# A change to a kernel

A Trainium2 kernel in raw Bass. Each change is traced through the code before it is run; then its result is given, and at the end why.

## The inputs

From the reference program:

~~~python
kernel_name = 'mk_cond_resid_d4_seqx_r4_4a1b00'
~~~

The reference program's inputs, by name, type and shape:

~~~text
x: float32 [64, 64, 1024]
itok_B_0_7: int32 [64]
itok_B_0_15: int32 [64]
itok_B_4_50: int32 [64]
itok_B_0_23: int32 [64]
L0_cond_W: float32 [1024, 1024]
L0_cond_Wr: float32 [8, 1024]
L0_cond_A: float32 [8, 16, 1024]
L0_cond_B: float32 [8, 1024, 16]
L1_cond_weights: float32 [16, 64, 64]
L2_cond_A: float32 [64, 1024, 16]
L2_cond_B: float32 [64, 16, 1024]
L3_cond_W: float32 [1024, 1024]
L3_cond_b: float32 [1024]
L3_cond_lora_As: float32 [32, 1024, 16]
L3_cond_lora_Bs: float32 [32, 16, 1024]
~~~

## The kernel

This version passes the check below. Lines that stand in the diff are not repeated here, as marked.

~~~python
import numpy as np
import concourse.bass as bass
from concourse import mybir
from contextlib import ExitStack
P = 128
TOKENS = 128
HALF = 512
def done(t):
    return t + 1
def at(i, n):
    return isinstance(i, int) and i == n
def wait(engine, sem, value):
    if isinstance(value, int) and value <= 0:
        return
    engine.wait_ge(sem, value)
class Piece:
    def __init__(self, shared, width, start, end):
        self.x = slice(start, end)
        lead = shared if start == 0 else 0
        self.own = slice(lead, lead + end - start)
        self.bank = slice(0, lead + end - start)
        self.w = slice(0 if start == 0 else shared + start, shared + end)
def cut(shared, width, edges):
    return [Piece(shared, width, a, b) for a, b in zip(edges, edges[1:])]
class Chain:
    def __init__(self, engine, sem, n):
        self.engine, self.sem, self.n, self.at = engine, sem, n, 0
    def begin(self, t):
        self.t, self.at = t, 0
    def link(self, instruction):
        self.at += 1
        assert self.at <= self.n
        instruction.then_inc(self.sem, 1)
        self.engine.wait_ge(self.sem, self.t * self.n + self.at)
def build(nc, x, W0, A0, Wr, B0, Wc, A2, B2, W3, bias3, A3, B3, lang_ids, ids, out):
    F32, F32R, I32, U32 = mybir.dt.float32, mybir.dt.float32r, mybir.dt.int32, mybir.dt.uint32
    ACT = mybir.ActivationFunctionType
    ALU = mybir.AluOpType
    TILES = x.shape[0]
    KB = W0.shape[1]
    D = W0.shape[2]
    RANK = B2.shape[3]
    EXPERTS = Wr.shape[2]
    ER = EXPERTS * RANK
    BT = TOKENS // Wc.shape[1]
    TB = Wc.shape[1]
    BR = BT * RANK
    BANDS = P // BR
    HL = ER + EXPERTS
    HALVES = D // HALF
    D3W = 2 * BR
    PIECES0 = cut(HL, D, (0, 256, 640, D))
    PIECES3 = cut(D3W, D, (0, 320, 672, D))
    KH = KB // HALVES
    LANG_BIAS, SCALE0, SCALE3 = 5.0, 2.0, 2.0
    STAGES = 4
    CH_W0, CH_B0, CH_W3, CHUNKS = 0, KB, KB + 1, 2 * KB + 1
    LANG, COND, AD2, AD3 = range(4)
    ctx = ExitStack()
    with ctx:
        def sb(name, shape, dt=F32):
            return ctx.enter_context(nc.sbuf_tensor(name, shape, dt))
        def pair(name, shape):
            return [sb(f"{name}_hi", shape, F32R), sb(f"{name}_lo", shape, F32R)]
        stage_ctx = ExitStack()
        stage = [stage_ctx.enter_context(nc.sbuf_tensor(f"stage{s}", [P, D], F32)) for s in range(STAGES)]
        stage_ctx.close()
        x3 = pair("x3", [P, KB, TOKENS])
        up3 = sb("up3", [P, D], F32R)
        outb = sb("outb", [P, D])
        w0 = pair("w0", [P, KB, HL + D])
        b0 = pair("b0", [P, D])
        w3 = [sb("w3_hi", [P, KB, D3W + D], F32R),
              sb("w3_lo", [P, KB, D], F32R)]
        d3 = w3[0][:, :, 0:D3W].rearrange("p k (c b r) -> p k c b r", c=2, b=BT)
# ... lines 76 to 87 stand in the diff
        ident = sb("ident", [P, P])
# ... lines 89 to 102 stand in the diff
        hgT = pair("hgT", [P, TOKENS])
        lg = sb("lg", [P, EXPERTS])
        top = sb("top", [P, 8])
        topi = sb("topi", [P, 8], U32)
        topf = sb("topf", [P, 2])
        gdiff = sb("gdiff", [P, 1])
        gexp = sb("gexp", [P, 1])
        gden = sb("gden", [P, 1])
        grec = sb("grec", [P, 1])
        gw = sb("gw", [P, 2])
        gsel = sb("gsel", [P, 2, EXPERTS])
        gates = sb("gates", [P, EXPERTS])
        def bank(name):
            return ctx.enter_context(nc.psum_tensor(name, [P, HALF], F32))
        ps_x1 = [bank(f"ps_x1_{n}") for n in range(len(PIECES0))]
        ps_x23 = [bank(f"ps_x23_{h}") for h in range(HALVES)]
        ps_out = [bank(f"ps_out_{n}") for n in range(len(PIECES3))]
        ps_hl, ps_d3 = ps_x1[0], ps_out[0]
        ps_h2, ps_h3T, ps_hgT = ps_x1[1], ps_x1[1], ps_out[1]
        hi, lo = 0, 1
        def sem(name):
            return ctx.enter_context(nc.semaphore(name))
        def sems(name, n=HALVES):
            return [sem(f"{name}{h}") for h in range(n)]
        ld_x, ld_mix, ld_d2, ld_up2, ld_d3, ld_up3 = map(sem, ("ld_x", "ld_mix", "ld_d2", "ld_up2", "ld_d3", "ld_up3"))
        ld_ids, ld_lang, ld_bias, ld_a0, ld_wr = map(sem, ("ld_ids", "ld_lang", "ld_bias", "ld_a0", "ld_wr"))
        ld_stage = [sem(f"ld_stage{s}") for s in range(STAGES)]
        st_out = sem("st_out")
# ... lines 131 to 147 stand in the diff
            with engine.Fori(2, TILES - 1) as i:
                step(i, True, True, True)
            step(TILES - 1, True, True, False)
            step(TILES, False, True, False)
        block = ctx.enter_context(nc.Block())
        @block.sync
        def _(sp):
            ids_at = ids_sb[:, :].rearrange("o (w t b) -> o w t b", w=3, b=BT)
            def load_x(t):
                wait(sp, dve_x, done(t - 1))
# ... lines 158 to 183 stand in the diff
                sp.dma_start(stage[n % STAGES][:, :], src).then_inc(ld_stage[n % STAGES], 16)
            load_x(0)
            sp.dma_start(upraw[:, :].rearrange("p (k e) -> p k e", k=KB), A0).then_inc(ld_a0, 16)
            sp.dma_start(wrraw[:, :, :], Wr).then_inc(ld_wr, 16)
            for n in range(STAGES):
                load_chunk(n)
            sp.dma_start(ids_sb[:, :], ids[None, :]).then_inc(ld_ids, 16)
            sp.dma_start(lang_sb[:, :], lang_ids[None, :].to_broadcast([P, TILES * BT])).then_inc(ld_lang, 16)
            for n in range(STAGES, CH_W3):
                load_chunk(n)
            load_x(1)
# ... lines 195 to 222 stand in the diff
                    load_down(i + 1, AD3, d3raw, A3, dve_d3, ld_d3)
                if back:
                    for made in dve_out:
                        wait(sp, made, done(i - 1))
                    sp.dma_start(out[i - 1], outb[:, :]).then_inc(st_out, 16)
            for i in (0, 1):
                step(i, True, i > 0, True)
            with sp.Fori(2, TILES - 2) as i:
                step(i, True, True, True)
            step(TILES - 2, True, True, True)
            step(TILES - 1, True, True, False)
            step(TILES, False, True, False)
            wait(sp, st_out, 16 * TILES)
        @block.gpsimd
        def _(pool):
            chain = Chain(pool, pool_const, CONSTS)
            chain.begin(0)
            chain.link(nc.gpsimd.memset(ident[:, :], 0.0))
            chain.link(nc.gpsimd.affine_select(out=ident[:, :], in_=ident[:, :], compare_op=ALU.not_equal, fill=1.0, base=0,
                                               pattern=[[-1, P]], channel_multiplier=1))
# ... lines 243 to 254 stand in the diff
                s = stage[n % STAGES]
                wait(pool, ld_stage[n % STAGES], 16 * (n // STAGES + 1))
                nc.gpsimd.tensor_tensor(out=s[:, own], in0=s[:, own], in1=ident[:, :], op=ALU.add).then_inc(pool_w, 1)
            def mix_identity(t):
                wait(pool, ld_mix, 16 * BT * done(t))
                wait(pool, pe_x2[1], done(t - 1))
                nc.gpsimd.tensor_tensor(out=mix[:, :], in0=mixraw[:, :], in1=ident[:, :], op=ALU.add).then_inc(pool_mix, 1)
            for k in range(KB):
                add_identity(CH_W0 + k)
            mix_identity(0)
            for k in range(STAGES):
                add_identity(CH_W3 + k)
            mix_identity(1)
            for k in range(STAGES, KB):
                add_identity(CH_W3 + k)
            with pool.Fori(2, TILES) as t:
                mix_identity(t)
        @block.scalar
        def _(act):
            def round_to(dst, src):
                return nc.scalar.activation(dst, src, ACT.Copy)
            def chunk_hi(n):
                if n == CH_B0:
                    wait(act, ld_stage[n % STAGES], 16 * (n // STAGES + 1))
                else:
                    wait(act, pool_w, n + 1 if n < CH_B0 else n)
                dst = w0[hi][:, n, HL:] if n < CH_B0 else b0[hi][:, :] if n == CH_B0 else w3[hi][:, n - CH_W3, D3W:]
                round_to(dst, stage[n % STAGES][:, :]).then_inc(act_w, 1)
            def x_hi(t):
# ... lines 284 to 303 stand in the diff
            wait(act, ld_wr, 16)
            round_to(w0[hi][:, :, ER:HL], wrraw[:, :, :]).then_inc(act_w0d, 1)
            for n in range(CH_W0, CH_W3):
                chunk_hi(n)
            def step(i, front, back, more):
# ... lines 309 to 327 stand in the diff
                        round_to(x3[hi][:, h * KH:(h + 1) * KH, :], ps_x23[h][:, :].rearrange("p (k t) -> p k t", k=KH)).then_inc(act_x3[h], 1)
# ... lines 329 to 357 stand in the diff
            def rest(dst, src, rounded):
                return nc.vector.tensor_tensor(out=dst, in0=src, in1=rounded.bitcast(F32), op=ALU.subtract)
            def chunk_lo(n):
                wait(dve, act_w, n + 1)
                src = stage[n % STAGES][:, :]
                if n < CH_B0:
                    i = rest(w0[lo][:, n, HL:], src, w0[hi][:, n, HL:])
                elif n == CH_B0:
                    i = rest(b0[lo][:, :], src, b0[hi][:, :])
                else:
                    i = rest(w3[lo][:, n - CH_W3, :], src, w3[hi][:, n - CH_W3, D3W:])
                i.then_inc(dve_w, 1)
# ... lines 370 to 389 stand in the diff
                chain.begin(t)
                chain.link(nc.vector.tensor_scalar(hpart[:, :], ps_d3[:, BR:2 * BR], SCALE3, None, ALU.mult))
                for b in range(BT):
# ... lines 393 to 401 stand in the diff
                chain.begin(t)
                chain.link(nc.vector.tensor_tensor(out=lg[:, :], in0=ps_hl[:, ER:HL], in1=rbias[:, t, :], op=ALU.add))
                meanwhile()
                chain.link(nc.vector.max(top[:, :], lg[:, :]))
                nc.vector.tensor_tensor(out=gdiff[:, :], in0=top[:, 1:2], in1=top[:, 0:1], op=ALU.subtract).then_inc(dve_diff, 1)
                chain.link(nc.vector.max_index(topi[:, :], top[:, :], lg[:, :]))
                chain.link(nc.vector.tensor_copy(topf[:, :], topi[:, 0:2]))
                wait(dve, act_exp, done(t))
                chain.link(nc.vector.tensor_scalar(gden[:, :], gexp[:, :], 1.0, None, ALU.add))
                chain.link(nc.vector.reciprocal(grec[:, :], gden[:, :]))
                chain.link(nc.vector.tensor_scalar(gw[:, 0:1], grec[:, :], SCALE0, None, ALU.mult))
                chain.link(nc.vector.tensor_scalar(gw[:, 1:2], gexp[:, :], gw[:, 0:1], None, ALU.mult))
                for j in range(2):
                    chain.link(nc.vector.tensor_scalar(gsel[:, j, :], iota_e[:, :], topf[:, j:j + 1], gw[:, j:j + 1],
                                                       ALU.is_equal, ALU.mult))
                chain.link(nc.vector.tensor_tensor(out=gates[:, :], in0=gsel[:, 0, :], in1=gsel[:, 1, :], op=ALU.add))
                nc.vector.tensor_tensor(out=hg[:, :, :], in0=ps_hl[:, 0:ER].rearrange("p (e r) -> p e r", r=RANK),
# ... lines 419 to 425 stand in the diff
            rest(w0[lo][:, :, 0:ER], upraw[:, :].rearrange("p (k e) -> p k e", k=KB), w0[hi][:, :, 0:ER])
            rest(w0[lo][:, :, ER:HL], wrraw[:, :, :], w0[hi][:, :, ER:HL]).then_inc(dve_w0d, 1)
            for n in range(CH_W0, CH_W0 + 2):
# ... lines 429 to 436 stand in the diff
                setup.link(nc.vector.tensor_copy(lang_f[rows, :], lang_at[rows, b, :]))
            setup.link(nc.vector.tensor_tensor(out=rbias[:, :, :], in0=lang_f[:, :, None].to_broadcast([P, TILES, EXPERTS]),
                                               in1=iota_e[:, None, :].to_broadcast([P, TILES, EXPERTS]), op=ALU.is_equal))
            setup.link(nc.vector.tensor_scalar(rbias[:, :, :], rbias[:, :, :], LANG_BIAS, None, ALU.mult))
            for n in range(CH_W0 + 2, CH_W3):
# ... lines 442 to 456 stand in the diff
                        own = slice(h * KH, (h + 1) * KH)
                        rest(x3[lo][:, own, :], ps_x23[h][:, :].rearrange("p (k t) -> p k t", k=KH), x3[hi][:, own, :]).then_inc(dve_x3[h], 1)
# ... lines 459 to 479 stand in the diff
                        nc.vector.tensor_tensor(out=outb[:, piece.x], in0=ps_out[n][:, piece.own], in1=bias_row[:, piece.x],
                                                op=ALU.add).then_inc(dve_out[n], 1)
            steps(dve, step)
        @block.tensor
        def _(pe):
            PASSES = ((hi, hi), (hi, lo), (lo, hi))
            def layer0(f, n, ks):
                piece = PIECES0[n]
                for k in ks:
                    for m, (a, c) in enumerate(PASSES):
                        last = nc.tensor.matmul(ps_x1[n][:, piece.bank], xT[a][:, k, :], w0[c][:, k, piece.w],
                                                start=k == 0 and m == 0, stop=k == KB - 1 and m == len(PASSES) - 1)
                return last
            def layer3(b, n):
                piece = PIECES3[n]
                wait(pe, dve_out[n], done(b - 1))
                for k in range(KB):
                    if at(b, 0) and n == 0:
                        wait(pe, dve_w, CH_W3 + k + 1)
                    for m, (a, c) in enumerate(PASSES):
                        bank, w = (piece.bank, piece.w) if c == hi else (piece.own, piece.x)
                        last = nc.tensor.matmul(ps_out[n][:, bank], x3[a][:, k, :], w3[c][:, k, w],
                                                start=k == 0 and m == 0, stop=k == KB - 1 and m == len(PASSES) - 1)
                return last
            wait(pe, pool_const, CONSTS)
            wait(pe, dve_w0d, 1)
            def step(i, front, back, more):
                f, b = i, 0 if at(i, 1) else i - 1
                if front:
                    wait(pe, dve_x, done(f))
                    wait(pe, act_x1[0], done(f - 1))
                    wait(pe, dve_hg, done(f - 1))
                if at(i, 0):
                    for k in range(KB):
                        wait(pe, dve_w, CH_W0 + k + 1)
                        for n in range(len(PIECES0)):
                            last = layer0(f, n, (k,))
                            if n == 0 and k == KB - 1:
                                last.then_inc(pe_hl, 1)
                    last.then_inc(pe_xT, 1)
                elif front:
                    layer0(f, 0, range(KB)).then_inc(pe_hl, 1)
                if back:
                    wait(pe, dve_h2T, done(b))
                    wait(pe, dve_up2, done(b))
                    for h in range(HALVES):
                        for k in range(KH):
                            last = nc.tensor.matmul(ps_x23[h][:, k * TOKENS:(k + 1) * TOKENS],
                                                    up2[:, (h * KH + k) * P:(h * KH + k + 1) * P], h2T[:, :],
                                                    start=False, stop=k == KH - 1, skip_group_check=True)
                        last.then_inc(pe_x3[h], 1)
                if front and back:
                    for n in (1, 2):
                        wait(pe, act_x1[n], done(f - 1))
                        layer0(f, n, range(KH) if n == 2 else range(KB))
                if front:
                    wait(pe, dve_hg, done(f))
                    wait(pe, dve_out[1], done(i - 2))
                    nc.tensor.transpose(ps_hgT[:, 0:TOKENS], hg[:, :, :].rearrange("p e r -> p (e r)"), ident[:, :]).then_inc(pe_hgT, 1)
                    if back:
                        layer0(f, 2, range(KH, KB)).then_inc(pe_xT, 1)
                    wait(pe, dve_hgT, done(f))
                    if at(f, 0):
                        wait(pe, dve_w, CH_B0 + 1)
                    for n, piece in enumerate(PIECES0):
                        for m, (a, c) in enumerate(PASSES):
                            last = nc.tensor.matmul(ps_x1[n][:, piece.own], hgT[a][:, :], b0[c][:, piece.x],
                                                    start=False, stop=m == len(PASSES) - 1, skip_group_check=True)
                        last.then_inc(pe_x1[n], 1)
                if back:
                    for h in range(HALVES):
                        wait(pe, dve_x3[h], done(b))
                    wait(pe, dve_d3, done(b))
                    layer3(b, 0).then_inc(pe_d3, 1)
                    layer3(b, 1)
                if front:
                    for n in range(len(PIECES0)):
# ... lines 557 to 570 stand in the diff
                    layer3(b, 2)
                    wait(pe, act_h3T, done(b))
                    wait(pe, dve_up3, done(b))
                    for n, piece in enumerate(PIECES3):
                        nc.tensor.matmul(ps_out[n][:, piece.own], h3T[:, :], up3[:, piece.x],
# ... lines 576 to 586 stand in the diff
           L1_cond_weights, L2_cond_A, L2_cond_B, L3_cond_W, L3_cond_b, L3_cond_lora_As, L3_cond_lora_Bs):
    import concourse.bacc as bacc
    from concourse.bass_utils import run_bass_kernel_spmd
    def a(v):
        return np.asarray(v)
    def contiguous(v):
        return np.ascontiguousarray(v)
    B, S, D = x.shape
    KB, TILES = D // P, B * S // TOKENS
    def by_block(m):
        m = a(m)
        m = m.reshape(m.shape[:-2] + (KB, P, m.shape[-1]))
        return contiguous(np.swapaxes(m, -3, -2))
    E, R, _ = L0_cond_A.shape
    arrays = {
        "x": by_block(np.swapaxes(a(x).reshape(TILES, TOKENS, D), 1, 2)),
        "w0": by_block(a(L0_cond_W).T),
        "a0": by_block(a(L0_cond_A).reshape(E * R, D).T),
        "wr": by_block(a(L0_cond_Wr).T),
        "b0": contiguous(a(L0_cond_B).transpose(0, 2, 1).reshape(E * R, D)),
        "wc": contiguous(a(L1_cond_weights)),
        "a2": contiguous(a(L2_cond_A).transpose(0, 2, 1)),
        "b2": by_block(a(L2_cond_B).transpose(0, 2, 1)),
        "w3": by_block(a(L3_cond_W).T),
        "bias3": contiguous(a(L3_cond_b)),
        "a3": by_block(a(L3_cond_lora_As)),
        "b3": contiguous(a(L3_cond_lora_Bs)),
        "lang_ids": contiguous(a(itok_B_0_7)),
        "ids": np.concatenate([a(itok_B_0_15), a(itok_B_4_50), a(itok_B_0_23)]),
    }
    nc = bacc.Bacc("TRN2", target_bir_lowering=False, num_devices=1)
    args = [nc.dram_tensor(n, v.shape, mybir.dt.from_np(v.dtype), kind="ExternalInput").ap() for n, v in arrays.items()]
    out = nc.dram_tensor("out", (TILES, TOKENS, D), mybir.dt.float32, kind="ExternalOutput").ap()
    build(nc, *args, out)
    r = run_bass_kernel_spmd(nc, [arrays], core_ids=[0])
    return r.results[0]["out"].reshape(B, S, D)
~~~

## The check

Each version is built for the chip and then run in the instruction-level simulator with its race detector on. The run must end, and the outputs must be finite and agree with the reference within bounds. A version can fail by a data race, a semaphore race, a deadlock, NaN or inf, wrong values, a read of memory that it has not written, or a refusal by the build. The simulator fills memory that was never written with NaN and refuses most reads of bytes that still belong to an earlier tile.

## Change 1, to the kernel above

~~~diff
--- before.py
+++ after.py
@@ -76,12 +76,15 @@
         bias_row = sb("bias_row", [P, D])
         xraw = sb("xraw", [P, KB, TOKENS])
         xT = pair("xT", [P, KB, TOKENS])
-        x12 = sb("x12", [P, D])
+        with nc.sbuf_tensor("x1", [P, D], F32) as x1:
+            pass
+        x2 = pair("x2", [P, D])
         upraw = sb("upraw", [P, D])
+        up2raw, up3raw = upraw[0:BR, :], upraw[BR:2 * BR, :]
         up2 = sb("up2", [P, D], F32R)
         d2raw = sb("d2raw", [P, BT, KB, RANK])
         d3raw = sb("d3raw", [P, BT, KB, RANK])
-        d2 = sb("d2", [P, KB, BT, BANDS, RANK])
+        d2 = sb("d2", [P, KB, 2, BT, RANK], F32R)
         mixraw = sb("mixraw", [P, P])
         mix = sb("mix", [P, P])
         wrraw = sb("wrraw", [P, KB, EXPERTS])
@@ -89,14 +92,13 @@
         ids_sb = sb("ids_sb", [1, 3 * TILES * BT], I32)
         lang_sb = sb("lang_sb", [P, TILES * BT], I32)
         lang_f = sb("lang_f", [P, TILES])
-        part_no = sb("part_no", [P, 1], I32)
-        h_sign = sb("h_sign", [P, 1])
-        band_sign = sb("band_sign", [P, 1])
+        own_batch = sb("own_batch", [BR, BT, TB])
         iota_e = sb("iota_e", [P, EXPERTS])
         rbias = sb("rbias", [P, TILES, EXPERTS])
         hpart = sb("hpart", [P, BR])
         hsum = sb("hsum", [P, BT, RANK])
-        hstack = sb("hstack", [P, BT, BANDS, RANK], F32R)
+        hstack = sb("hstack", [P, BANDS, BT, RANK], F32R)
+        h2 = sb("h2", [BR, TOKENS])
         h2T = sb("h2T", [P, TOKENS], F32R)
         h3T = sb("h3T", [P, TOKENS], F32R)
         hg = sb("hg", [P, EXPERTS, RANK])
@@ -131,17 +133,18 @@
         pe_hl, pe_xT, pe_hgT, pe_d2, pe_d3, pe_h3T = map(sem, ("pe_hl", "pe_xT", "pe_hgT", "pe_d2", "pe_d3", "pe_h3T"))
         pe_x2, pe_x3 = map(sems, ("pe_x2", "pe_x3"))
         pe_x1, pe_out = sems("pe_x1", len(PIECES0)), sems("pe_out", len(PIECES3))
-        act_w, act_w0d, act_x, act_exp, act_d2, act_up2, act_d3, act_up3, act_hgT, act_h2T, act_h3T = map(
-            sem, ("act_w", "act_w0d", "act_x", "act_exp", "act_d2", "act_up2", "act_d3", "act_up3", "act_hgT", "act_h2T", "act_h3T"))
+        act_w, act_w0d, act_x, act_exp, act_d2, act_up2, act_d3, act_up3, act_hgT, act_fold, act_h2T, act_h3T = map(
+            sem, ("act_w", "act_w0d", "act_x", "act_exp", "act_d2", "act_up2", "act_d3", "act_up3", "act_hgT", "act_fold", "act_h2T", "act_h3T"))
         act_x2, act_x3 = map(sems, ("act_x2", "act_x3"))
         act_x1 = sems("act_x1", len(PIECES0))
-        dve_w, dve_w0d, dve_x, dve_diff, dve_hg, dve_up2, dve_d3, dve_up3, dve_hgT, dve_h2T, dve_h3 = map(
-            sem, ("dve_w", "dve_w0d", "dve_x", "dve_diff", "dve_hg", "dve_up2", "dve_d3", "dve_up3", "dve_hgT", "dve_h2T", "dve_h3"))
-        dve_x3 = sems("dve_x3")
+        dve_w, dve_w0d, dve_x, dve_diff, dve_hg, dve_up2, dve_d3, dve_up3, dve_hgT, dve_d2, dve_own, dve_h2T, dve_h3 = map(
+            sem, ("dve_w", "dve_w0d", "dve_x", "dve_diff", "dve_hg", "dve_up2", "dve_d3", "dve_up3", "dve_hgT", "dve_d2", "dve_own", "dve_h2T", "dve_h3"))
+        dve_x2, dve_x3 = map(sems, ("dve_x2", "dve_x3"))
         dve_out = sems("dve_out", len(PIECES3))
         pool_const, pool_w, pool_mix = map(sem, ("pool_const", "pool_w", "pool_mix"))
-        ch_setup, ch_gate, ch_h3 = map(sem, ("ch_setup", "ch_gate", "ch_h3"))
-        CONSTS = 10
+        ch_setup, ch_gate, ch_h2, ch_h3 = map(sem, ("ch_setup", "ch_gate", "ch_h2", "ch_h3"))
+        EARLY = CH_W3 + 4
+        CONSTS = 8
         def steps(engine, step):
             for i in (0, 1):
                 step(i, True, i > 0, True)
@@ -158,26 +161,17 @@
                 sp.dma_start(xraw[:, :, :], x[t]).then_inc(ld_x, 16)
             def index(which, t, b, n):
                 return sp.value_load(ids_at[0:1, which - 1, t, b:b + 1], min_val=0, max_val=n - 1)
-            def load_mix(t):
-                wait(sp, pool_mix, done(t - 1))
-                for b in range(BT):
-                    own = slice(b * TB, (b + 1) * TB)
-                    sp.dma_start(mixraw[own, own], Wc[index(COND, t, b, Wc.shape[0])]).then_inc(ld_mix, 16)
-            def load_down(t, which, raw, table, free, arrived):
+            def load_chosen(t, which, table, into, free, arrived):
+                chosen = [index(which, t, b, table.shape[0]) for b in range(BT)]
                 wait(sp, free, done(t - 1))
                 for b in range(BT):
-                    sp.dma_start(raw[:, b, :, :], table[index(which, t, b, table.shape[0])]).then_inc(arrived, 16)
-            def load_up(t, which, table, arrived):
-                for b in range(BT):
-                    src = table[index(which, t, b, table.shape[0])]
-                    sp.dma_start(upraw[b * P // BT:(b + 1) * P // BT, :],
-                                 src[None, :, :].to_broadcast([BANDS, RANK, D])).then_inc(arrived, 16)
-            def load_up2(t):
-                wait(sp, dve_up3, done(t - 1))
-                load_up(t, AD2, A2, ld_up2)
-            def load_up3(t):
-                wait(sp, dve_up2, done(t))
-                load_up(t, AD3, B3, ld_up3)
+                    sp.dma_start(into(b), table[chosen[b]]).then_inc(arrived, 16)
+            def load_mix(t):
+                load_chosen(t, COND, Wc, lambda b: mixraw[b * TB:(b + 1) * TB, b * TB:(b + 1) * TB], pool_mix, ld_mix)
+            def load_down(t, which, raw, table, free, arrived):
+                load_chosen(t, which, table, lambda b: raw[:, b, :, :], free, arrived)
+            def load_up(t, which, raw, table, free, arrived):
+                load_chosen(t, which, table, lambda b: raw[b * RANK:(b + 1) * RANK, :], free, arrived)
             def load_chunk(n):
                 wait(sp, dve_w, n - STAGES + 1)
                 src = W0[:, n] if n < CH_B0 else B0 if n == CH_B0 else W3[:, n - CH_W3]
@@ -195,28 +189,24 @@
             wait(sp, ld_ids, 16)
             wait(sp, pool_const, CONSTS)
             load_mix(0)
-            load_down(0, AD2, d2raw, B2, act_d2, ld_d2)
+            load_down(0, AD2, d2raw, B2, dve_d2, ld_d2)
+            wait(sp, dve_w0d, 1)
+            load_up(0, AD2, up2raw, A2, dve_up2, ld_up2)
             load_down(0, AD3, d3raw, A3, dve_d3, ld_d3)
-            wait(sp, dve_w0d, 1)
-            load_up2(0)
             for n in range(CH_W3, CH_W3 + STAGES):
                 load_chunk(n)
+            sp.dma_start(bias_row[:, :], bias3[None, :].to_broadcast([P, D])).then_inc(ld_bias, 16)
             def step(i, front, back, more):
-                if front and not at(i, 0):
-                    load_up2(i)
+                if front:
+                    load_up(i, AD3, up3raw, B3, dve_up3, ld_up3)
                 if more:
                     load_mix(i + 1)
                 if at(i, 0):
-                    for n in range(CH_W3 + STAGES, CH_W3 + STAGES + 2):
+                    for n in range(CH_W3 + STAGES, CHUNKS):
                         load_chunk(n)
                 if more:
-                    load_down(i + 1, AD2, d2raw, B2, act_d2, ld_d2)
-                if front:
-                    load_up3(i)
-                if at(i, 0):
-                    for n in range(CH_W3 + STAGES + 2, CHUNKS):
-                        load_chunk(n)
-                    sp.dma_start(bias_row[:, :], bias3[None, :].to_broadcast([P, D])).then_inc(ld_bias, 16)
+                    load_down(i + 1, AD2, d2raw, B2, dve_d2, ld_d2)
+                    load_up(i + 1, AD2, up2raw, A2, dve_up2, ld_up2)
                 if more and not (isinstance(i, int) and i + 2 >= TILES):
                     load_x(i + 2)
                 if more:
@@ -243,12 +233,12 @@
             chain.link(nc.gpsimd.memset(mixraw[:, :], 0.0))
             chain.link(nc.gpsimd.iota(iota_e[:, :], pattern=[[1, EXPERTS]], base=0, channel_multiplier=0,
                                       allow_small_or_imprecise_dtypes=True))
-            chain.link(nc.gpsimd.memset(band_sign[:, :], 0.0))
-            for b in range(BT):
-                chain.link(nc.gpsimd.memset(band_sign[b * TB + TB // 2:(b + 1) * TB, :], -1.0))
             chain.link(nc.gpsimd.memset(hsum[:, :, :], 0.0))
-            chain.link(nc.gpsimd.memset(h2T[:, :].bitcast(F32), 0.0))
-            chain.link(nc.gpsimd.iota(part_no[:, :], pattern=[[0, 1]], base=0, channel_multiplier=1))
+            chain.link(nc.gpsimd.memset(own_batch[:, :, :], 1.0))
+            chain.link(nc.gpsimd.affine_select(out=own_batch[:, :, :], in_=own_batch[:, :, :], compare_op=ALU.is_ge, fill=0.0,
+                                               base=0, pattern=[[-RANK, BT], [0, TB]], channel_multiplier=1))
+            chain.link(nc.gpsimd.affine_select(out=own_batch[:, :, :], in_=own_batch[:, :, :], compare_op=ALU.is_ge, fill=0.0,
+                                               base=RANK - 1, pattern=[[RANK, BT], [0, TB]], channel_multiplier=-1))
             def add_identity(n):
                 k = n - CH_W0 if n < CH_B0 else n - CH_W3
                 own = slice(k * P, (k + 1) * P)
@@ -284,20 +274,16 @@
                 wait(act, ld_x, 16 * done(t))
                 wait(act, pe_xT, done(t - 1))
                 round_to(xT[hi][:, :, :], xraw[:, :, :]).then_inc(act_x, 1)
-            def down2(t):
-                wait(act, ld_d2, 16 * BT * done(t))
-                wait(act, pe_d2, done(t - 1))
-                for b in range(BT):
-                    last = round_to(d2[:, :, b, :, :], d2raw[:, b, :, None, :].to_broadcast([P, KB, BANDS, RANK]))
-                last.then_inc(act_d2, 1)
-            def down3_hi(t):
-                wait(act, ld_d3, 16 * BT * done(t))
-                wait(act, pe_d3, done(t - 1))
-                round_to(d3[:, :, hi, :, :].rearrange("p k b r -> p b k r"), d3raw[:, :, :, :]).then_inc(act_d3, 1)
-            def up_hi(t, arrived, free, dst, made):
+            def down_hi(t, arrived, free, dst, raw, made):
                 wait(act, arrived, 16 * BT * done(t))
                 wait(act, free, done(t - 1))
-                round_to(dst[:, :], upraw[:, :]).then_inc(made, 1)
+                round_to(dst[:, :, hi, :, :].rearrange("p k b r -> p b k r"), raw[:, :, :, :]).then_inc(made, 1)
+            def up_hi(t, arrived, free, dst, raw, made):
+                wait(act, arrived, 16 * BT * done(t))
+                wait(act, free, done(t - 1))
+                for band in (0, 1):
+                    last = round_to(dst[band * BR:(band + 1) * BR, :], raw)
+                last.then_inc(made, 1)
             x_hi(0)
             wait(act, ld_a0, 16)
             round_to(w0[hi][:, :, 0:ER], upraw[:, :].rearrange("p (k e) -> p k e", k=KB)).then_inc(act_w0d, 1)
@@ -309,19 +295,20 @@
                 f, b = i, i - 1
                 if back:
                     wait(act, pe_d2, done(b))
-                    for n in range(BT):
-                        own = slice(n * TB, (n + 1) * TB)
-                        last = round_to(h2T[own, own], ps_h2[own, own])
+                    round_to(h2[:, :], ps_h2[BR:2 * BR, 0:TOKENS]).then_inc(act_fold, 1)
+                    wait(act, dve_own, done(b))
+                    for band in (0, 2):
+                        last = round_to(h2T[band * BR:(band + 1) * BR, :], h2[:, :])
                     last.then_inc(act_h2T, 1)
-                    if at(i, 1):
-                        wait(act, dve_w, CHUNKS)
-                    up_hi(b, ld_up3, pe_out[-1], up3, act_up3)
+                if at(i, 1):
+                    for n in range(EARLY, CHUNKS):
+                        chunk_hi(n)
+                    wait(act, dve_w, CHUNKS)
+                if back:
+                    up_hi(b, ld_up3, pe_out[-1], up3, up3raw, act_up3)
                 if front:
                     wait(act, dve_diff, done(f))
                     nc.scalar.activation(gexp[:, :], gdiff[:, :], ACT.Exp).then_inc(act_exp, 1)
-                if at(i, 0):
-                    chunk_hi(CH_W3)
-                    chunk_hi(CH_W3 + 1)
                 if back:
                     for h in range(HALVES):
                         wait(act, pe_x3[h], done(b))
@@ -329,29 +316,24 @@
                 if front:
                     wait(act, pe_hgT, done(f))
                     round_to(hgT[hi][:, :], ps_hgT[:, 0:TOKENS]).then_inc(act_hgT, 1)
-                    down2(f)
-                    up_hi(f, ld_up2, pe_x3[1], up2, act_up2)
-                if at(i, 0):
-                    chunk_hi(CH_W3 + 2)
-                    chunk_hi(CH_W3 + 3)
-                if front:
+                    down_hi(f, ld_d2, pe_d2, d2, d2raw, act_d2)
                     for n, piece in enumerate(PIECES0):
                         wait(act, pe_x1[n], done(f))
-                        round_to(x12[:, piece.x], ps_x1[n][:, piece.own]).then_inc(act_x1[n], 1)
+                        round_to(x1[:, piece.x], ps_x1[n][:, piece.own]).then_inc(act_x1[n], 1)
                 if more:
                     x_hi(i + 1)
-                if front:
-                    down3_hi(f)
                 if back:
                     wait(act, pe_h3T, done(b))
                     round_to(h3T[:, :], ps_h3T[:, 0:TOKENS]).then_inc(act_h3T, 1)
                 if front:
                     for h in range(HALVES):
                         wait(act, pe_x2[h], done(f))
-                        round_to(x12[:, h * HALF:(h + 1) * HALF], ps_x23[h][:, :]).then_inc(act_x2[h], 1)
+                        round_to(x2[hi][:, h * HALF:(h + 1) * HALF], ps_x23[h][:, :]).then_inc(act_x2[h], 1)
+                    up_hi(f, ld_up2, pe_x3[1], up2, up2raw, act_up2)
+                    down_hi(f, ld_d3, pe_d3, d3, d3raw, act_d3)
                 if at(i, 0):
-                    for k in range(4, KB):
-                        chunk_hi(CH_W3 + k)
+                    for n in range(CH_W3, EARLY):
+                        chunk_hi(n)
             steps(act, step)
         @block.vector
         def _(dve):
@@ -370,20 +352,25 @@
             def x_lo(t):
                 wait(dve, act_x, done(t))
                 rest(xT[lo][:, :, :], xraw[:, :, :], xT[hi][:, :, :]).then_inc(dve_x, 1)
-            def down3_lo(t):
-                wait(dve, act_d3, done(t))
-                rest(d3[:, :, lo, :, :].rearrange("p k b r -> p b k r"), d3raw[:, :, :, :],
-                     d3[:, :, hi, :, :].rearrange("p k b r -> p b k r")).then_inc(dve_d3, 1)
-            def up_lo(t, rounded, dst, made):
+            def down_lo(t, rounded, dst, raw, made):
                 wait(dve, rounded, done(t))
-                nc.vector.scalar_tensor_tensor(out=dst[:, :], in0=dst[:, :].bitcast(F32), scalar=band_sign[:, :], in1=upraw[:, :],
-                                               op0=ALU.mult, op1=ALU.add).then_inc(made, 1)
+                rest(dst[:, :, lo, :, :].rearrange("p k b r -> p b k r"), raw[:, :, :, :],
+                     dst[:, :, hi, :, :].rearrange("p k b r -> p b k r")).then_inc(made, 1)
+            def up_lo(t, rounded, dst, raw, beside, made):
+                wait(dve, rounded, done(t))
+                for band in (2, 3):
+                    last = rest(dst[band * BR:(band + 1) * BR, :], raw, dst[beside * BR:(beside + 1) * BR, :])
+                last.then_inc(made, 1)
+            def h2_sum(t, chain):
+                wait(dve, act_fold, done(t))
+                chain.begin(t)
+                chain.link(nc.vector.tensor_tensor(out=h2[:, :], in0=ps_h2[0:BR, 0:TOKENS], in1=h2[:, :], op=ALU.add))
+                nc.vector.tensor_tensor(out=h2[:, :], in0=h2[:, :], in1=own_batch[:, :, :].rearrange("p b t -> p (b t)"),
+                                        op=ALU.mult).then_inc(dve_own, 1)
             def h2_lo(t):
                 wait(dve, act_h2T, done(t))
-                for b in range(BT):
-                    own = slice(b * TB, (b + 1) * TB)
-                    last = nc.vector.scalar_tensor_tensor(out=h2T[own, own], in0=h2T[own, own].bitcast(F32), scalar=h_sign[own, :],
-                                                          in1=ps_h2[own, own], op0=ALU.mult, op1=ALU.add)
+                for band in (1, 3):
+                    last = rest(h2T[band * BR:(band + 1) * BR, :], h2[:, :], h2T[0:BR, :])
                 last.then_inc(dve_h2T, 1)
             def h3_stack(t, chain):
                 wait(dve, pe_d3, done(t))
@@ -393,9 +380,9 @@
                     rows, cols = slice(b * TB, (b + 1) * TB), slice(b * RANK, (b + 1) * RANK)
                     chain.link(nc.vector.scalar_tensor_tensor(out=hsum[rows, b, :], in0=ps_d3[rows, cols], scalar=SCALE3,
                                                               in1=hpart[rows, cols], op0=ALU.mult, op1=ALU.add))
-                whole = hsum[:, :, None, :].to_broadcast([P, BT, BANDS // 2, RANK])
-                chain.link(nc.vector.tensor_copy(hstack[:, :, 0::2, :], whole))
-                nc.vector.tensor_tensor(out=hstack[:, :, 1::2, :], in0=whole, in1=hstack[:, :, 0::2, :].bitcast(F32),
+                whole = hsum[:, None, :, :].to_broadcast([P, BANDS // 2, BT, RANK])
+                chain.link(nc.vector.tensor_copy(hstack[:, 0::2, :, :], whole))
+                nc.vector.tensor_tensor(out=hstack[:, 1::2, :, :], in0=whole, in1=hstack[:, 0::2, :, :].bitcast(F32),
                                         op=ALU.subtract).then_inc(dve_h3, 1)
             def gate(t, chain, meanwhile):
                 wait(dve, pe_hl, done(t))
@@ -419,7 +406,8 @@
                                         in1=gates[:, :, None].to_broadcast([P, EXPERTS, RANK]), op=ALU.mult).then_inc(dve_hg, 1)
             gate_chain = Chain(dve, ch_gate, 11)
             h3_chain = Chain(dve, ch_h3, 4)
-            setup = Chain(dve, ch_setup, 6)
+            h2_chain = Chain(dve, ch_h2, 1)
+            setup = Chain(dve, ch_setup, 4)
             setup.begin(0)
             x_lo(0)
             wait(dve, act_w0d, 2)
@@ -429,8 +417,6 @@
                 chunk_lo(n)
             wait(dve, ld_lang, 16)
             wait(dve, pool_const, CONSTS)
-            setup.link(nc.vector.tensor_scalar(part_no[:, :], part_no[:, :], RANK, None, ALU.bitwise_and))
-            setup.link(nc.vector.tensor_scalar(h_sign[:, :], part_no[:, :], -1.0 / RANK, None, ALU.mult))
             lang_at = lang_sb[:, :].rearrange("p (t b) -> p b t", b=BT)
             for b in range(BT):
                 rows = slice(b * TB, (b + 1) * TB)
@@ -442,15 +428,22 @@
                 chunk_lo(n)
             def step(i, front, back, more):
                 f, b = i, i - 1
-                if back:
+                def meanwhile():
+                    if at(i, 1):
+                        chunk_lo(EARLY)
+                    elif back:
+                        up_lo(b, act_up3, up3, up3raw, 1, dve_up3)
+                if back:
+                    h2_sum(b, h2_chain)
                     h2_lo(b)
                 if front:
-                    gate(f, gate_chain, lambda: up_lo(b, act_up3, up3, dve_up3) if back else None)
-                elif back:
-                    up_lo(b, act_up3, up3, dve_up3)
-                if at(i, 0):
-                    chunk_lo(CH_W3)
-                    chunk_lo(CH_W3 + 1)
+                    gate(f, gate_chain, meanwhile)
+                else:
+                    meanwhile()
+                if at(i, 1):
+                    for n in range(EARLY + 1, CHUNKS):
+                        chunk_lo(n)
+                    up_lo(b, act_up3, up3, up3raw, 1, dve_up3)
                 if back:
                     for h in range(HALVES):
                         wait(dve, act_x3[h], done(b))
@@ -459,21 +452,24 @@
                 if front:
                     wait(dve, act_hgT, done(f))
                     rest(hgT[lo][:, :], ps_hgT[:, 0:TOKENS], hgT[hi][:, :]).then_inc(dve_hgT, 1)
-                    up_lo(f, act_up2, up2, dve_up2)
-                if at(i, 0):
-                    chunk_lo(CH_W3 + 2)
-                    chunk_lo(CH_W3 + 3)
+                    down_lo(f, act_d2, d2, d2raw, dve_d2)
                 if back:
                     h3_stack(b, h3_chain)
                 if more:
                     x_lo(i + 1)
                 if front:
-                    down3_lo(f)
+                    for h in range(HALVES):
+                        wait(dve, act_x2[h], done(f))
+                        own = slice(h * HALF, (h + 1) * HALF)
+                        rest(x2[lo][:, own], ps_x23[h][:, :], x2[hi][:, own]).then_inc(dve_x2[h], 1)
+                    up_lo(f, act_up2, up2, up2raw, 0, dve_up2)
+                    down_lo(f, act_d3, d3, d3raw, dve_d3)
                 if at(i, 0):
-                    for k in range(4, KB):
-                        chunk_lo(CH_W3 + k)
-                    wait(dve, ld_bias, 16)
-                if back:
+                    for n in range(CH_W3, EARLY):
+                        chunk_lo(n)
+                if back:
+                    if at(b, 0):
+                        wait(dve, ld_bias, 16)
                     wait(dve, st_out, 16 * done(b - 1))
                     for n, piece in enumerate(PIECES3):
                         wait(dve, pe_out[n], done(b))
@@ -557,14 +553,14 @@
                         wait(pe, act_x1[n], done(f))
                 if back:
                     wait(pe, dve_h3, done(b))
-                    nc.tensor.transpose(ps_h3T[:, 0:TOKENS], hstack[:, :, :, :].rearrange("p b c r -> p (b c r)").bitcast(F32),
+                    nc.tensor.transpose(ps_h3T[:, 0:TOKENS], hstack[:, :, :, :].rearrange("p c b r -> p (c b r)").bitcast(F32),
                                         ident[:, :]).then_inc(pe_h3T, 1)
                 if front:
                     wait(pe, pool_mix, done(f))
                     for h in range(HALVES):
                         for k in range(KH):
                             last = nc.tensor.matmul(ps_x23[h][:, k * TOKENS:(k + 1) * TOKENS],
-                                                    x12[:, (h * KH + k) * P:(h * KH + k + 1) * P], mix[:, :],
+                                                    x1[:, (h * KH + k) * P:(h * KH + k + 1) * P], mix[:, :],
                                                     start=k == 0, stop=False, skip_group_check=True)
                         last.then_inc(pe_x2[h], 1)
                 if back:
@@ -576,11 +572,13 @@
                                          start=False, stop=True, skip_group_check=True).then_inc(pe_out[n], 1)
                 if front:
                     for h in range(HALVES):
-                        wait(pe, act_x2[h], done(f))
-                    wait(pe, act_d2, done(f))
+                        wait(pe, dve_x2[h], done(f))
+                    wait(pe, dve_d2, done(f))
                     for k in range(KB):
-                        last = nc.tensor.matmul(ps_h2[:, 0:TOKENS], d2[:, k, :, :, :].rearrange("p b c r -> p (b c r)"),
-                                                x12[:, k * TOKENS:(k + 1) * TOKENS], start=k == 0, stop=k == KB - 1)
+                        for a in (hi, lo):
+                            last = nc.tensor.matmul(ps_h2[0:D3W, 0:TOKENS], d2[:, k, :, :, :].rearrange("p c b r -> p (c b r)"),
+                                                    x2[a][:, k * TOKENS:(k + 1) * TOKENS],
+                                                    start=k == 0 and a == hi, stop=k == KB - 1 and a == lo)
                     last.then_inc(pe_d2, 1)
             steps(pe, step)
 def kernel(x, itok_B_0_7, itok_B_0_15, itok_B_4_50, itok_B_0_23, L0_cond_W, L0_cond_Wr, L0_cond_A, L0_cond_B,
~~~

### Trace

1. Hunks in order.
 - Buffers: `x12` becomes `x1` (allocated and closed at once) and pair `x2`; `up2raw`/`up3raw` are row slices of `upraw`; `d2` becomes F32R hi/lo; `own_batch` and `h2` are new; `hstack` is reordered.
 - Semaphores: `act_fold`, `dve_d2`, `dve_own`, `dve_x2`, `ch_h2` are added; `EARLY = CH_W3 + 4`; `CONSTS = 8`.
 - Sync: loaders rewritten; chunk loads and bias moved.
 - Pool: sign constants replaced by `own_batch`; the `h2T` memset is gone.
 - Scalar: new fold, banded rounds; W3 chunks split between step 0 and step 1.
 - Vector: `h2_sum`, banded rests, `meanwhile`, the same chunk split.
 - Tensor: d2 products over hi and lo, 64 output rows.

2. Sizes. The halves of 512 and the edges up to 640 give D = 1024, KB = 8. The old pool chain had 8 + BT links against `CONSTS = 10`, so BT = 2, TB = 64. `upraw` holds KB × ER columns, so ER = 128. The old `band_sign` split at TB//2 = 32 fits RANK = 16, BR = 32, BANDS = 4, D3W = 64. Then CH_B0 = 8, CH_W3 = 9, EARLY = 13, CHUNKS = 17. New pool links: ident 2, mixraw, iota, hsum, own_batch 3, total 8. Setup: two copies plus two rbias links, total 4. Both agree.

3. Does `x1` get overwritten while live? It closes at once, so `x2_hi`, the next and equal-sized tensor, can take its bytes, as `x3` takes those of `stage`. The mix products of half h read only x1 columns h*512 to (h+1)*512 before `pe_x2[h]`; ACT writes `x2[hi]` of that half after `wait(act, pe_x2[h], done(f))`. The next x1 write is in step f+1, behind `wait(act, pe_d2, done(b))`, and that d2 group itself waited on `dve_x2`. Overlay is ordered.

4. Space in bytes per partition: x3, up3, outb 16384; w0 74240; b0 8192; w3 67584; bias_row, xraw 8192; xT 8192; x2 8192; upraw, up2 8192; d2raw, d3raw, d2 4096; mixraw, mix 1024; wrraw 256; ident and own_batch 1024; iota, hpart, hsum 288; five 512-byte tensors 2560; hgT 1024; gating about 230. That is about 209670, plus 68 per tile. Against about 208 KiB usable, more than 40 tiles fit. TILES is B * S // TOKENS = 64 * 64 // 128 = 32, so the build is not shown to refuse.

5. New operands. Mask: `p - 16b >= 0`, then `15 - p + 16b >= 0`, keeps p in [16b, 16b+15], one RANK band per batch. The d2 product writes rows 0:32 (hi) and 32:64 (lo); ACT copies rows 32:64 to `h2`, and DVE adds rows 0:32 after `act_fold`. In `up_lo`, `up2raw` starts at partition 0 with beside 0, and `up3raw` at 32 with beside 1. In `h2_lo`, both inputs start at 0. So the two SBUF inputs of each DVE instruction share a quadrant, which the Trainium skill's VectorE: DVE Perf Modes page requires to avoid its hang. All four bands of `h2T` are written (0 and 2 by ACT, 1 and 3 by DVE), so dropping its memset leaves nothing unwritten.

6. Is bank `ps_x1[1]`, shared by x1, h3T and h2, ordered? Within a step the transpose follows `act_x1`, the d2 products follow `act_h3T`, and the next `layer0(f, 1, …)` follows `wait(pe, dve_h2T, done(b))`, itself after both readers of `ps_h2`. Ordered.

7. Sync preamble: chunks 9..12 wait `dve_w` 6..9, all supplied by the vector preamble (chunks 0..8). d2, up2 and d3 of tile 0 and x of tile 1 are issued there. Sync step 0 loads up3 of tile 0, mix 1, then chunks 13..16 waiting for `dve_w` 10..13. DVE step 0 ends with chunks 9..12, reaching 13, and none of its earlier waits needs sync's step 0. So step 0 runs through, and all of 13..16 can be loaded.

8. Pool: after chunks 9..12 it does `mix_identity(1)` behind `pe_x2[1]` of tile 0, then chunks 13..16. Tensor step 0 supplies that count. Pool is not stuck.

9. Step 1 on the scalar engine (i = 1, a Python int, front and back true). After fold and h2T:
 `for n in range(EARLY, CHUNKS): chunk_hi(n)` issues rounds 13..16, then `wait(act, dve_w, CHUNKS)` asks for 17. Only after it come `up_hi`, and then `wait(act, dve_diff, done(f))` and the `ACT.Exp` with `act_exp`.
 Who brings `dve_w` to 17, and when?

10. Step 1 on the vector engine. `dve_w` stands at 13. `h2_sum`, `h2_lo`, then `gate(f, gate_chain, meanwhile)`. Inside gate, `meanwhile()` takes the `at(i, 1)` arm: `chunk_lo(EARLY)`, chunk 13, so `dve_w` = 14. Then max, gdiff, max_index, topf and `wait(dve, act_exp, done(t))`, with t = 1, so a value of 2. Chunks 14, 15 and 16 stand after gate: `for n in range(EARLY + 1, CHUNKS): chunk_lo(n)`.
 `act_exp` is 1 from step 0; its second increment is the scalar instruction behind `wait(act, dve_w, CHUNKS)`. Only `chunk_lo` increments `dve_w`. So ACT holds at 14 < 17 and DVE holds at 1 < 2, each needing what the other issues later.

11. Could another path break the circle? Each engine executes its own stream's waits in order, and the Trainium skill's PSUM page gives the ScalarE and VectorE queues as strict FIFO, so Exp cannot pass the wait and chunk 14 cannot pass gate. The old code finished every `chunk_lo` in step 0, so its `wait(act, dve_w, CHUNKS)` needed nothing from step 1's gate. The circle closes on every schedule.

12. Is something met before it? Stage overlap: chunks 13..16 use stages 1, 2, 3, 0, under x3_lo, up3, outb and x3_hi. `up3` and `x3` writes come after the wait for 17, and outb after all vector chunks; no early overwrite. Tile 0's `upraw` loads follow `wait(sp, dve_w0d, 1)`, so the A0 reads are finished. `d2raw` reload waits `dve_d2`, and d2 writes wait `pe_d2`. No race appears before step 1.

13. Weighing: values, masks, overlays and counts hold through step 0. The certain fault is the circular wait in step 1 between `wait(act, dve_w, CHUNKS)` and `wait(dve, act_exp, done(t))`. The near-full SBUF is only a possibility. The forecast is a deadlock.

Verdict before the run: it deadlocks (chance of passing: 3 in 100).

### Result

The version deadlocked.

~~~text
DeadlockException: Deadlock detected!
simulate(): machine quiescent with 52 timeline(s) still parked — deadlock:
  core 0 I-1054: parked on SemWait { wait: SyncWait { sync_type: semaphore, id: 151, ant_name: Some("dve_w"), wait_mode: sem_ge_imm, wait_value: Some(17), wait_reg: None }, receive_overhead_ns: 4 }
  core 0 I-1309: parked on SemWait { wait: SyncWait { sync_type: semaphore, id: 135, ant_name: Some("act_exp"), wait_mode: sem_ge_imm, wait_value: Some(2), wait_reg: None }, receive_overhead_ns: 7 }
  core 0 I-1802: parked on SemWait { wait: SyncWait { sync_type: semaphore, id: 155, ant_name: Some("dve_hg"), wait_mode: sem_ge_imm, wait_value: Some(2), wait_reg: None }, receive_overhead_ns: 29 }
[cut]
~~~

## Trying a fix

Steps 9 and 10 found it: I-1054, the scalar engine, waits for `dve_w` 17 while I-1309, in the vector engine's `gate`, waits for `act_exp` 2. I-1802's `dve_hg` 2 follows; the message is cut. All four late `chunk_lo` must precede that exp wait; `meanwhile` already does, and the overlay guard stays.

~~~diff
--- before.py
+++ after.py
@@ -431,5 +431,6 @@
                 def meanwhile():
                     if at(i, 1):
-                        chunk_lo(EARLY)
+                        for n in range(EARLY, CHUNKS):
+                            chunk_lo(n)
                     elif back:
                         up_lo(b, act_up3, up3, up3raw, 1, dve_up3)
@@ -442,6 +443,4 @@
                     meanwhile()
                 if at(i, 1):
-                    for n in range(EARLY + 1, CHUNKS):
-                        chunk_lo(n)
                     up_lo(b, act_up3, up3, up3raw, 1, dve_up3)
                 if back:
~~~

`meanwhile` now takes `dve_w` from 13 to 17 using only the scalar rounds of chunks 13 to 16, which stand before the scalar wait for 17. Then `up_hi` and Exp can run, and `act_exp` reaches 2. Chain counts, chunk order and space stay as they were. The stage overlay remains guarded. The risk is a later fault in the `x1` overlay, the masks or the reloads that the early stop hid; the printed waits order them. Chance of passing: 88 in 100.

The patched version passed the check.

The run confirms that the circle is gone and that the overlays and reloads raise no fault in the simulator; the patched version was not run on a chip. It cures the fault but gives up the split around the gate: chunks 14 to 16 now precede `max`, so Exp comes after them. "must precede that exp wait" holds only while the scalar order stays; Exp could instead precede the wait for 17 in step 1.

## Why change 1 failed

The deciding rule comes from the code: a wait holds back whatever its engine's stream issues later, so a wait for a count of some work may not stand before an instruction that the other engine needs in order to reach that count. Before the change, the vector engine had issued the whole of that work in step 0, ahead of the step 1 gate. The Trainium skill's page on debugging hangs names unsatisfiable semaphore waits as a cause, so a chip would hang too (not run).

The trace in hindsight. Steps 9 and 10 decided it, and both hold; step 11 rightly rules out a way round. Recounted: `CONSTS` 8, the four setup links, the stage order 1, 2, 3, 0, and the byte sum of about 209670 plus 68 per tile. The doubt left in steps 4 and 13, SBUF space, is settled: the program was built and ran to the deadlock. That run did not reach the step 3 and 6 orderings in later steps; the patched version ran through them and passed.

To carry over. When setup work is moved from one step into a later one across two engines, list each engine's stream in order and check that no wait for a count of that work stands before an instruction the other engine needs in order to reach that count.
